# A change to a kernel

A Trainium2 kernel in raw Bass. Each change is traced through the code before it is run; then its result is given, and at the end why.

## The inputs

From the reference program:

~~~python
kernel_name = 'mk_lm_tower_d2_tok_ids256_r4_bc803a'
~~~

The reference program's inputs, by name, type and shape:

~~~text
x: int32 [8, 1024]
itok_BS_0_99998: int32 [8, 1024]
L0_tok_weight: float32 [25000, 64]
L0_attn_Wq: float32 [64, 64]
L0_attn_bq: float32 [64]
L0_attn_Wk: float32 [64, 64]
L0_attn_bk: float32 [64]
L0_attn_Wv: float32 [64, 64]
L0_attn_bv: float32 [64]
L0_attn_Wg: float32 [64, 192]
L0_attn_bg: float32 [192]
L0_attn_input_bias: float32 [64]
L0_attn_norm_scale: float32 [64]
L0_ffn_Wq_pk: float32 [64, 512]
L0_ffn_pk_keys: float32 [2, 64, 8, 32]
L0_ffn_Wq: float32 [64, 512]
L0_ffn_keys_table: float32 [32768, 64]
L0_ffn_values_table: float32 [32768, 64]
L0_ffn_Wo: float32 [512, 64]
L1_attn_Wq: float32 [64, 64]
L1_attn_bq: float32 [64]
L1_attn_Wk: float32 [64, 64]
L1_attn_bk: float32 [64]
L1_attn_Wv: float32 [64, 64]
L1_attn_bv: float32 [64]
L1_attn_Wf: float32 [64, 64]
L1_attn_bf: float32 [64]
L1_attn_Wi: float32 [64, 64]
L1_attn_bi: float32 [64]
L1_attn_Wo: float32 [64, 64]
L1_attn_bo: float32 [64]
L1_ffn_router_w: float32 [8, 64]
L1_ffn_w1: float32 [8, 64, 64]
L1_ffn_b1: float32 [8, 64]
L1_ffn_w2: float32 [8, 64, 64]
L1_ffn_b2: float32 [8, 64]
~~~

## The kernel

This version passes the check below. Parts that the changes do not touch are left out, as marked.

~~~python
from contextlib import ExitStack
import concourse.bass as bass
from concourse import mybir
from concourse.alu_op_type import AluOpType as ALU
F32 = mybir.dt.float32
BF16 = mybir.dt.bfloat16
I32 = mybir.dt.int32
U32 = mybir.dt.uint32
ACT = mybir.ActivationFunctionType
AX = mybir.AxisListType.X
P = 128
D = 64
BATCH, SEQ = 8, 1024
TILES = BATCH * SEQ // P
ROW_TILES = SEQ // P
HEADS = 8
PAIRS = HEADS // 2
TOPK = 16
# ... lines 19 to 21 left out
HALF = D // 2
GROUPS = HALF // 2
# ... lines 24 to 32 stand in the diff
LOTS = [(0, 1, 16), (1, 1, 8), (2, 2, 5), (4, 4, 3), (8, 8, 1)]
STARTS = [0]
# ... lines 35 to 38 left out
def wait(eng, sem, value):
    if not isinstance(value, int) or value > 0:
        eng.wait_ge(sem, value)
class Parts:
    pass
class Steps:
    def __init__(self, eng, sem, done, total):
        self.eng, self.sem, self.done, self.total, self.n = eng, sem, done, total, 0
    def link(self, ins):
# ... lines 48 to 53 stand in the diff
          router, up, down, down_bias, out):
    V = tok_w.shape[0]
    ctx = ExitStack()
    with ctx:
        def sb(name, shape, dt=F32):
            return ctx.enter_context(nc.sbuf_tensor(name, shape, dt))
        def ps(name, shape, dt=F32):
            return ctx.enter_context(nc.psum_tensor(name, shape, dt))
        def sem(name):
# ... lines 63 to 70 stand in the diff
        starts = sb("starts", [P, TOPK], BF16)
        start_steps = sb("start_steps", [P, TOPK], BF16)
        count16 = sb("count16", [P, TOPK], BF16)
# ... lines 74 to 103 left out
        absf, expf, lnf = sb("absf", [D, P]), sb("expf", [D, P]), sb("lnf", [D, P])
# ... lines 105 to 107 left out
        osig = sb("osig", [P, D])
# ... lines 109 to 128 left out
        wt = [sb(f"wt{p}", [P, HEADS, TOPK]) for p in range(2)]
        qs = [sb(f"qs{p}", [P, PAIRS, P]) for p in range(2)]
        got = sb("got", [P, RING, TOPK, 2 * D])
        ktmp = sb("ktmp", [P, 2 * D])
        kt = sb("kt", [P, PAIRS, SEQ])
        vc = sb("vc", [P, ROW_TILES * HEADS * D])
        nmax = sb("nmax", [P, HEADS])
        rsum = sb("rsum", [P, HEADS])
        rrec = sb("rrec", [P, HEADS])
        pr = sb("pr", [P, SEQ])
        prt = sb("prt", [P, ROW_TILES, P])
# ... lines 140 to 153 left out
        hid_t = sb("hid_t", [P, 4, P])
        comb_t = sb("comb_t", [EXPERTS, P])
# ... lines 156 to 162 stand in the diff
        weighed, states = sb("weighed", [P, 2, 2, P]), sb("states", [P, HALF, P])
        den, den_rec = sb("den", [P, 1]), sb("den_rec", [P, 1])
        def layer(n):
            s = Parts()
# ... lines 167 to 172 stand in the diff
            s.w, s.y, s.den, s.dr = weighed, states, den, den_rec
            s.proj, s.gated = sem(f"proj_ps{n}"), sem(f"gates_begun{n}")
            s.gates_ready, s.nq_ready = sem(f"gates_ready{n}"), sem(f"nq_ready{n}")
            s.spread, s.scanned = sem(f"spread_ps{n}"), sem(f"scanned{n}")
            s.yq_ready, s.hraw = sem(f"yq_ready{n}"), sem(f"read_out_ps{n}")
# ... lines 178 to 188 left out
        s_const_pool = sem("const_pool")
# ... lines 190 to 201 left out
        s_fr = sem("front_steps")
# ... lines 203 to 209 left out
        s_tk = sem("topk_steps")
        s_idx = sem("idx_ready")
# ... lines 212 to 218 stand in the diff
        s_kt = sem("kt_stored")
        s_sc = sem("scores_ps_full")
        s_nm = sem("max_ready")
        s_nms = sem("max_steps")
        s_p = sem("probs_ready")
        s_pps = sem("probs_t_ps")
        s_pt = sem("probs_t")
# ... lines 226 to 248 left out
        block = ctx.enter_context(nc.Block())
        def tile_loop(eng, front, heads, tail, heads_first=False):
# ... lines 251 to 281 stand in the diff
            sp.dma_start(ids[:, 1, :], itok_ids).then_inc(s_ids, 16)
            loads = [(w0_sb[:, :], w0), (ib_sb[:, :], input_bias), (ns_sb[:, :], norm_scale.broadcast_to([P, D])),
# ... lines 284 to 287 left out
            for dst, src in loads:
                sp.dma_start(dst, src).then_inc(s_w, 16)
# ... lines 290 to 294 left out
            def store(t):
                sp.wait_ge(s_yout, t + 1)
                sp.dma_start(out[bass.ts(t, P), :], y_out[:, :]).then_inc(s_out, 16)
# ... lines 298 to 300 left out
            sp.wait_ge(s_out, 16 * TILES)
        N_LOADS = 16 * (12 + 16)
        @block.gpsimd
        def _(pool):
            pool.memset(ident[:, :], 0.0)
            pool.memset(causal[:, :], 0.0)
            pool.memset(row_sel[:, :, :, :], 0.0).then_inc(s_const_pool, 1)
            pool.wait_ge(s_const_pool, 1)
# ... lines 309 to 318 stand in the diff
                own_wait()
                for n in range(2):
                    pool.indirect_dma_start(emb[:, n, :], None, tok_w,
                                            bass.IndirectOffsetOnAxis(ap=tok_idx[:, n:n + 1], axis=0)
                                            ).then_inc(s_tok, 16)
            def gather_head(h, t, p):
                if not isinstance(t, int) or HEADS * t + h >= RING:
                    pool.wait_ge(s_kv, HEADS * t + h + 1 - RING)
                    own_wait()
                for r in range(TOPK):
                    n = h * TOPK + r
                    pool.indirect_dma_start(got[:, h % RING, r, :], None, kv_table,
                                            bass.IndirectOffsetOnAxis(ap=idx[p][:, n:n + 1], axis=0)
# ... lines 332 to 346 stand in the diff
            dve.memset(pkk_sb[:, :, :], 0.0).then_inc(s_const_dve, 1)
            dve.memset(half_sel[:, :], 0.0)
            dve.memset(ones_col[:, :], 1.0)
            for a in range(TOPK):
# ... lines 351 to 361 left out
                dve.memset(padded[:, :], 0.0)
            dve.memset(mx[:, :], 0.0)
# ... lines 364 to 371 stand in the diff
            dve.memset(half_sel[0:D, 0:1], 1.0)
            dve.memset(half_sel[D:P, 1:2], 1.0)
            dve.memset(keep[:, :].rearrange("p (b j) -> p b j", j=ROW_TILES)[:, :, 0:1], 0.0)
# ... lines 375 to 377 left out
            dve.tensor_tensor(differ[:, :], idf[:, 0, :], idf[:, 1, :], ALU.not_equal)
            dve.tensor_scalar(neg[:, :, :], idf[:, :, :], 0.0, float(V), ALU.is_lt, ALU.mult).then_inc(s_start, 1)
# ... lines 380 to 382 left out
            dve.tensor_scalar(rows[:, :, 0:TILES], idf[:, :, :], 0.0, float(V - 1), ALU.max, ALU.min
# ... lines 384 to 390 stand in the diff
            def own_wait():
                dve.sem_inc(s_turn_dve, 1)
            def ask_root(r, x, scale, add):
                dve.tensor_scalar(r.v[:, :], x, scale, add, ALU.mult, ALU.add).then_inc(r.asked, 1)
            def inverse_root(st, r, done):
                dve.wait_ge(r.guess, done)
# ... lines 397 to 411 left out
            def recur(s, g0, t, st):
                banks = [s.wide[g][:, :].rearrange("p (i a n) -> p i a n", i=2, a=2) for g in range(2)]
                for g in (g0, g0 + 1):
                    dve.wait_ge(s.spread, GROUPS * t + g + 1)
                    st.link(dve.tensor_tensor(s.w[:, g % 2, :, :], banks[g % 2][:, :, 1, :],
                                              s.k2[:, None, :].broadcast_to([P, 2, P]), ALU.mult))
                    for i in range(2):
                        last = dve.tensor_tensor_scan(s.y[:, 2 * g + i, :], banks[g % 2][:, i, 0, :],
                                                      s.w[:, g % 2, i, :], s.mc0[:, 2 * g + i:2 * g + i + 1],
                                                      ALU.mult, ALU.add)
                    last.then_inc(s.scanned, 1)
                    if g % 4 == 3:
                        dve.wait_ge(s.scanned, GROUPS * t + g + 1)
                        a = slice(2 * (g - 3), 2 * (g + 1))
                        st.link(dve.tensor_copy(s.mc[:, a], s.y[:, a, P - 1]))
# ... lines 427 to 437 stand in the diff
                st.link(dve.tensor_tensor_scan(s.nst[:, 1:P + 1], s.gates[:, 0, :], s.ik[:, :], s.nst[:, 0:1],
                                               ALU.mult, ALU.add))
                dve.tensor_tensor(s.nq[:, :], s.nst[:, 1:P + 1], s.q2[0:D, :], ALU.mult).then_inc(s.nq_ready, 1)
            steps = Parts()
            def front(k, t, p):
                s = lay[0]
                x1_t = x1[:, bass.ds((t & 3) * D, D)]
                if k == 0:
                    steps.front = st = Steps(dve, s_fr, t, FRONT_STEPS)
                    dve.wait_ge(s_tok, 32 * (t + 1))
                    dve.scalar_tensor_tensor(out=x0[:, :], in0=emb[:, 1, :], scalar=differ[:, bass.ds(t, 1)],
                                             in1=emb[:, 0, :], op0=ALU.mult, op1=ALU.add).then_inc(s_tokused, 1)
                    dve.tensor_copy(tok_idx[:, :], rows[:, :, bass.ds(t + 1, 1)].rearrange("p a b -> p (a b)")
# ... lines 451 to 457 stand in the diff
                    dve.wait_ge(s.gated, t + 1)
                    st.link(dve.tensor_scalar(soft_in[:, :], soft_in[:, :], 1.0, None, ALU.add))
                    st.link(dve.reciprocal(li[:, :], soft_in[:, :]))
                    st.link(dve.tensor_scalar(li[:, :], li[:, :], -20.0, 10.0, ALU.mult, ALU.add))
                    st.link(dve.scalar_tensor_tensor(out=lf[:, :], in0=wide_f[1][0:D, 2 * P:3 * P], scalar=0.0,
                                                     in1=lnf[:, :], op0=ALU.max, op1=ALU.add))
                    st.link(dve.tensor_scalar(lf[:, :], lf[:, :], -1.0, None, ALU.mult))
                    st.link(dve.tensor_scalar(mx[:, 0:1], mx[:, P:P + 1], keep[0:D, bass.ds(t, 1)], None, ALU.mult))
                    st.link(dve.tensor_tensor_scan(mx[:, 1:P + 1], lf[:, :], li[:, :], mx[:, 0:1], ALU.add, ALU.max))
                    st.link(dve.tensor_tensor(fe[:, 0, :], lf[:, :], mx[:, 0:P], ALU.add))
                    dve.tensor_tensor(fe[:, 0, :], fe[:, 0, :], mx[:, 1:P + 1], ALU.subtract)
# ... lines 469 to 476 stand in the diff
                    st.link(dve.reciprocal(osig[:, :], osig[:, :]))
                if 6 <= k < 6 + GROUPS // 2:
                    recur(s, 2 * (k - 6), t, st)
                if k == 14:
# ... lines 481 to 487 stand in the diff
                    st.link(dve.tensor_tensor_reduce(sq[:, :], h0[:, :], h0[:, :], 1.0, 0.0, ALU.mult, ALU.add,
                                                     ss[:, :]))
                    ask_root(root_f, ss[:, :], 1.0 / D, 1e-8)
                if k == 15:
                    inverse_root(st, root_f, 3 * t + 2)
                    st.link(dve.scalar_tensor_tensor(out=h0[:, :], in0=h0[:, :], scalar=root_f.y[:, 0:1],
                                                     in1=ns_sb[:, :], op0=ALU.mult, op1=ALU.mult))
# ... lines 495 to 520 left out
            def topk(k, t, p):
                full = [P, HEADS, TOPK, TOPK]
                flat = [P, HEADS * TOPK, TOPK]
                hot_f = hot[:, :, :, :].rearrange("p h r a -> p (h r) a")
                hotv_f = hotv[:, :, :, :].rearrange("p h r a -> p (h r) a")
                if k == 0:
                    steps.topk = st = Steps(dve, s_tk, t, TOPK_STEPS)
# ... lines 528 to 534 stand in the diff
                    last.then_inc(s_top, 1)
                    dve.wait_ge(s_top, t + 1)
                    st.link(best8(8, sims_left))
                if k == 2:
                    st.link(best8_at(8, sims_left))
                    dve.tensor_copy(at_f[:, :, :], best_at[:, :, :])
                    for (a0, na, nb), at in zip(LOTS, [0, 16, 24, 34, 46]):
# ... lines 542 to 551 left out
                if k == 4:
                    st.link(final8(st, 8, cand_left))
                    dve.tensor_tensor(wt[p][:, :, :], fin[:, :, :], fin[:, :, 0:1].broadcast_to([P, HEADS, TOPK]),
                                      ALU.subtract).then_inc(s_wexp, 1)
# ... lines 556 to 571 left out
                if k == 7:
# ... lines 573 to 577 left out
                    dve.tensor_tensor(idx[p][:, :].rearrange("p (h r) -> p h r", h=HEADS), key0[:, :, :],
                                      head_base[:, :, None].broadcast_to([P, HEADS, TOPK]), ALU.add
                                      ).then_inc(s_idx, 1)
                if k == 8:
                    dve.wait_ge(s_wexpd, t + 1)
                    st.link(dve.tensor_reduce(wsum[:, :], wt[p][:, :, :], AX, ALU.add))
                    st.link(dve.reciprocal(wsum[:, :], wsum[:, :]))
# ... lines 585 to 607 stand in the diff
                    dve.wait_ge(s_os, n)
                    if h == 0:
                        wait(dve, s_atps, t)
                    dve.tensor_scalar(att[:, h * D:(h + 1) * D], score_ps[:, 0:D], rrec[:, h:h + 1], None,
                                      ALU.mult).then_inc(s_att, 1)
            def tail(k, t):
                s = lay[1]
                if k == 2:
                    steps.tail = st = Steps(dve, s_ts, t, TAIL_STEPS)
                    dve.wait_ge(s_wo, t + 1)
                    st.link(dve.tensor_tensor(x2[:, :], wide_t[1][:, 0:D], x1[:, bass.ds((t & 3) * D, D)], ALU.add))
# ... lines 619 to 633 stand in the diff
                    recur(s, 2 * (k - 7), t, st)
                if k == 15:
# ... lines 636 to 642 stand in the diff
                    st.link(dve.tensor_tensor(x3[:, :], wide_t[0][:, 0:D], x2[:, :], ALU.add))
# ... lines 644 to 648 left out
                if k == 20:
                    dve.wait_ge(s_up, t + 1)
                    st.link(dve.tensor_reduce(lmax[:, :], logit_ps, AX, ALU.max))
                    dve.tensor_scalar(lmax[:, :], lmax[:, :], -1.0, None, ALU.mult).then_inc(s_lm, 1)
                if k == 21:
# ... lines 654 to 667 left out
                    dve.scalar_tensor_tensor(out=combine[:, :], in0=probs[:, :], scalar=two_rec[:, 0:1],
                                             in1=chosen[:, :], op0=ALU.mult, op1=ALU.mult).then_inc(s_cmb, 1)
                    dve.wait_ge(s_cmb, t + 1)
                    dve.wait_ge(s_gelu, t + 1)
                    dve.tensor_tensor(hid[:, :, :], hid[:, :, :], combine[:, :, None].broadcast_to([P, EXPERTS, D]),
                                      ALU.mult).then_inc(s_hid, 1)
                if k == 23:
                    dve.wait_ge(s_y, t + 1)
# ... lines 676 to 682 stand in the diff
            act.wait_ge(s_const_dve, 2)
            def guess_root(r, done):
                act.wait_ge(r.asked, done)
                act.activation(r.l[:, :], r.v[:, :], ACT.Ln).then_inc(r.logged, 1)
                act.wait_ge(r.logged, done)
                act.activation(r.g[:, :], r.l[:, :], ACT.Exp, scale=-0.5).then_inc(r.guess, 1)
            def front(k, t, p):
# ... lines 690 to 692 left out
                if k == 2:
                    act.wait_ge(s_xtps, 2 * t + 1)
                    act.copy(xt0[0:D, :], wide_f[1][0:D, 0:P]).then_inc(s_xt, 1)
                if k == 3:
                    act.wait_ge(s.proj, t + 1)
                    i_ps, f_ps = wide_f[1][0:D, P:2 * P], wide_f[1][0:D, 2 * P:3 * P]
                    wait(act, s.yq_ready, QUARTERS * t)
                    act.activation(absf[:, :], f_ps, ACT.Abs).then_inc(s_act0, 1)
# ... lines 701 to 712 stand in the diff
                if k == 14:
# ... lines 714 to 716 left out
                if k == 17:
                    act.wait_ge(s_xtps, 2 * t + 2)
                    act.copy(xt2[:, :], wide_f[1][0:D, 0:P]).then_inc(s_xt, 1)
                if k == 18:
                    act.wait_ge(s_qpkps, t + 1)
                    act.copy(qpk[:, :, :].rearrange("p c n -> p (c n)"), wide_f[0][:, :]).then_inc(s_qpk, 1)
                if k == 19:
                    wait(act, s_top, t)
                    for c in range(2):
                        act.wait_ge(s_simps, 2 * t + c + 1)
                        act.copy(sims[:, HEADS * c:HEADS * (c + 1), :].rearrange("p h k -> p (h k)"),
                                 wide_f[c][:, :]).then_inc(s_sim, 1)
                if k == 20:
                    act.wait_ge(s_q, t + 1)
                    wait(act, s_sc, HEADS * (t - 1))
                    act.activation(qs[p][:, :, :].rearrange("p c n -> p (c n)"), wide_f[0][:, :], ACT.Copy,
                                   scale=D ** -0.5).then_inc(s_qs, 1)
# ... lines 734 to 767 stand in the diff
                    act.wait_ge(s_atps, t + 1)
                    act.copy(att_t[:, :, :].rearrange("p c n -> p (c n)"), wide_t[0][:, :]).then_inc(s_att_t, 1)
                if k == 2:
                    guess_root(root_t, 2 * t + 1)
                if k == 4:
                    act.wait_ge(s_xtps_t, 3 * t + 1)
                    act.copy(xt3[0:D, :], wide_t[0][0:D, 0:P]).then_inc(s_xt_t, 1)
                if k == 5:
# ... lines 776 to 779 left out
                    act.copy(s.q2[:, :], wide_t[0][:, P:2 * P]).then_inc(s.gated, 1)
                if k == 16:
                    act.wait_ge(s_xtps_t, 3 * t + 2)
                    act.copy(ht[0:D, :], wide_t[1][0:D, 0:P]).then_inc(s_xt_t, 1)
                if k == 17:
                    guess_root(root_t, 2 * t + 2)
                if k == 19:
                    act.wait_ge(s_xtps_t, 3 * t + 3)
                    act.copy(xt4[0:D, :], wide_t[1][0:D, 0:P]).then_inc(s_xt_t, 1)
# ... lines 789 to 794 left out
                if k == 22:
                    act.wait_ge(s_hps, t + 1)
                    act.copy(comb_t[:, :], wide_t[1][0:EXPERTS, 0:P])
                    act.copy(hid_t[:, :, :].rearrange("p c n -> p (c n)"), wide_t[0][:, :]).then_inc(s_hidt, 1)
            tile_loop(act, front, heads, tail)
# ... lines 800 to 823 stand in the diff
                    pe.wait_ge(s_xn, 2 * t + (1 if k == 1 else 2))
                    pe.transpose(wide_f[1][:, 0:P], xn_f[:, :], ident[:, :]).then_inc(s_xtps, 1)
                if k == 2:
                    pe.wait_ge(s_xt, 2 * t + 1)
                    wait(pe, s_qs, t)
                    for c in (0, P):
                        pe.matmul(wide_f[0][:, c:c + P], w0_sb[:, c:c + P], xt0[:, :], start=True, stop=True)
                    pe.matmul(wide_f[0][:, 2 * P:2 * P + D], xt0[:, :], w0_sb[:, 2 * P:2 * P + D],
                              start=True, stop=True)
                    for n in range(3):
                        last = pe.matmul(wide_f[1][0:D, n * P:(n + 1) * P],
                                         w0_sb[:, 2 * P + D * (n + 1):2 * P + D * (n + 2)], xt0[:, :],
                                         start=True, stop=True)
                    last.then_inc(s.proj, 1)
                if k == 5:
# ... lines 839 to 846 stand in the diff
                        last = pe.matmul(wide_f[0][:, c * P:(c + 1) * P], wqpk_sb[:, c * P:(c + 1) * P], xt2[:, :],
                                         start=True, stop=True)
                    last.then_inc(s_qpkps, 1)
                if k == 18:
                    pe.wait_ge(s_qpk, t + 1)
                    for c in range(4):
                        last = pe.matmul(wide_f[c // 2][:, 256 * (c % 2):256 * (c % 2 + 1)], qpk[:, c, :],
                                         pkk_sb[:, c, :], start=True, stop=True)
                        if c % 2:
                            last.then_inc(s_simps, 1)
                if k == 19:
                    pe.wait_ge(s_sim, 2 * (t + 1))
                    for c in range(PAIRS):
# ... lines 860 to 882 stand in the diff
                    return
                c, half = h // 2, slice(D * (h % 2), D * (h % 2 + 1))
                if part == 0:
                    pe.wait_ge(s_kt, PAIRS * t + c + 1)
# ... lines 887 to 910 stand in the diff
                if k == 0:
                    pe.wait_ge(s_att, HEADS * (t + 1))
                    wait(pe, s_hidt, t)
                    for c in range(PAIRS):
                        last = pe.transpose(wide_t[0][:, c * P:(c + 1) * P], att[:, c * P:(c + 1) * P], ident[:, :])
                    last.then_inc(s_atps, 1)
                if k == 1:
                    pe.wait_ge(s_att_t, t + 1)
                    wait(pe, s_yout, t)
# ... lines 920 to 923 left out
                if k == 3:
                    pe.wait_ge(s_xnt, 2 * t + 1)
                    pe.transpose(wide_t[0][:, 0:P], xn_t[:, :], ident[:, :]).then_inc(s_xtps_t, 1)
# ... lines 927 to 935 left out
                if k == 6:
# ... lines 937 to 944 stand in the diff
                if k == 16:
                    pe.wait_ge(s_xt_t, 3 * t + 2)
                    pe.matmul(wide_t[0][:, 0:D], ht[:, :], wo1_sb[:, :], start=True, stop=True).then_inc(s_wo1, 1)
                if k == 18:
                    pe.wait_ge(s_xnt, 2 * t + 2)
                    pe.transpose(wide_t[1][:, 0:P], xn_t[:, :], ident[:, :]).then_inc(s_xtps_t, 1)
# ... lines 951 to 968 left out
            tile_loop(pe, front, heads, tail, heads_first=True)
def kernel(**a):
    import numpy as np
    import concourse.bacc as bacc
    from concourse.bass_utils import run_bass_kernel_spmd
    a = {k: np.asarray(v) for k, v in a.items()}
    row = lambda w, b: np.concatenate([w, b[None, :]], axis=0)
    def ids(v):
        return np.ascontiguousarray(v.reshape(TILES, P).T)
    k0, q0 = (row(a[f"L0_attn_W{n}"], a[f"L0_attn_b{n}"]) for n in "kq")
    v0, g0 = row(a["L0_attn_Wv"], a["L0_attn_bv"]), row(a["L0_attn_Wg"], a["L0_attn_bg"])
    k1, q1, i1, f1 = (row(a[f"L1_attn_W{n}"].T, a[f"L1_attn_b{n}"]) for n in "kqif")
    feeds = {
        "x_ids": ids(a["x"]), "itok_ids": ids(a["itok_BS_0_99998"]), "tok_w": a["L0_tok_weight"],
        "w0": np.concatenate([k0, k0, q0, q0, g0[:, 2 * D:], v0, g0[:, :2 * D]], axis=1),
        "input_bias": a["L0_attn_input_bias"].reshape(D, 1), "norm_scale": a["L0_attn_norm_scale"].reshape(1, D),
        "wqpk": a["L0_ffn_Wq_pk"],
        "pk_keys": a["L0_ffn_pk_keys"].transpose(0, 2, 3, 1).reshape(2 * HEADS, DIM_KEY, NUM_KEYS),
# ... lines 987 to 1005 left out
~~~

## The check

Each version is built for the chip and then run in the instruction-level simulator with its race detector on. The run must end, and the outputs must be finite and agree with the reference within bounds. A version can fail by a data race, a semaphore race, a deadlock, NaN or inf, wrong values, a read of memory that it has not written, or a refusal by the build. The simulator fills memory that was never written with NaN and refuses most reads of bytes that still belong to an earlier tile.

## Change 1, to the kernel above

~~~diff
--- before.py
+++ after.py
@@ -24,9 +24,12 @@
 QUARTERS = 4
 TICKS = 32
 HEAD_TICKS = TICKS // HEADS
+EARLY = 12
+EMBED_AT = 16
 TAIL_AT = 8
-ATTEND = 8
+ATTEND = 10
 RING = 4
+ACT_FROM = 8
 EPS = 1e-5
 LOWEST = -3.0e38
 MASKED = -1.0e30
@@ -48,6 +51,9 @@
         self.n += 1
         ins.then_inc(self.sem, 1)
         self.eng.wait_ge(self.sem, self.done * self.total + self.n)
+    def at(self, done):
+        self.done = done
+        return self
     def close(self):
         assert self.n == self.total, (self.n, self.total)
 def tower(nc, x_ids, itok_ids, tok_w, w0, input_bias, norm_scale, wqpk, pk_keys, wq, kv_table, wo, w1, wo1,
@@ -63,8 +69,8 @@
             return ctx.enter_context(nc.semaphore(name))
         ident = sb("ident", [P, P])
         ident_b = sb("ident_b", [P, P], BF16)
-        causal = sb("causal", [P, 2 * SEQ - P], BF16)
-        row_sel = sb("row_sel", [D, HALF, 2, D])
+        causal = sb("causal", [P, P], BF16)
+        row_sel = sb("row_sel", [P, HALF, 2, D], BF16)
         half_sel = sb("half_sel", [P, 2])
         ones_col = sb("ones_col", [D, 1])
         keep = sb("keep", [P, TILES])
@@ -156,7 +162,8 @@
         res = sb("res", [P, D])
         y_out = sb("y_out", [P, D])
         score_ps = ps("score_ps", [P, SEQ])
-        head_ps = [ps(f"head_ps{s}", [P, 512]) for s in range(2)]
+        head_ps = ps("head_ps", [P, 512])
+        read_ps = ps("read_ps", [P, 512])
         wide_f = [ps(f"wide_f{s}", [P, 512]) for s in range(2)]
         wide_t = [ps(f"wide_t{s}", [P, 512]) for s in range(2)]
         logit_ps = wide_t[1][:, 256:256 + EXPERTS]
@@ -167,6 +174,10 @@
             s.wide = (wide_f, wide_t)[n]
             s.k2, s.q2 = sb(f"k2_{n}", [P, P]), sb(f"q2_{n}", [P, P])
             s.gates = sb(f"gates{n}", [D, 3, P])
+            s.rest = sb(f"gates_rest{n}", [D, 2, P])
+            s.top = sb(f"gates_top{n}", [P, 2, P], BF16)
+            s.middle = sb(f"gates_middle{n}", [D, 2, P], BF16)
+            s.low = sb(f"gates_low{n}", [D, 2, P], BF16)
             s.ik = sb(f"ik{n}", [D, P])
             s.nst, s.nq = sb(f"nst{n}", [D, P + 1]), sb(f"nq{n}", [D, P])
             s.mc, s.mc0 = sb(f"mc{n}", [P, HALF]), sb(f"mc0_{n}", [P, HALF])
@@ -212,7 +223,8 @@
         s_got = [sem(f"rows_in{h}") for h in range(HEADS)]
         s_q = sem("q_ps")
         s_qs = sem("q_scaled")
-        s_gw = sem("rows_weighted")
+        s_gw = sem("rows_weighted_dve")
+        s_gwa = sem("rows_weighted_act")
         s_kv = sem("kv_summed")
         s_kvc = sem("kv_copied")
         s_ktps = sem("kt_ps_full")
@@ -251,31 +263,34 @@
             def there(t):
                 return not isinstance(t, int) or 0 <= t < TILES
             def background(k, t, p):
-                if there(t + 1):
-                    front(k, t + 1, 1 - p)
+                if there(t + 1) and k < TICKS - EARLY:
+                    front(k + EARLY, t + 1, 1 - p)
+                if there(t + 2) and k >= TICKS - EARLY:
+                    front(k + EARLY - TICKS, t + 2, p)
                 if k >= TAIL_AT and there(t - 1):
                     tail(k - TAIL_AT, t - 1)
-            def foreground(k, t, p):
+            def foreground(k, t, j):
                 if there(t - 1):
-                    heads(k + TICKS, t - 1, 1 - p)
+                    heads(k + TICKS, t - 1, (j - 1) % ROW_TILES)
                 if there(t):
-                    heads(k, t, p)
-            def tile(t, p):
+                    heads(k, t, j)
+            def tile(t, j):
                 for k in range(TICKS):
                     if heads_first:
-                        foreground(k, t, p)
-                    background(k, t, p)
+                        foreground(k, t, j)
+                    background(k, t, j % 2)
                     if not heads_first:
-                        foreground(k, t, p)
-            tile(-1, 1)
-            tile(0, 0)
-            tile(1, 1)
-            with eng.Fori(0, (TILES - 4) // 2) as i:
-                tile(2 * i + 2, 0)
-                tile(2 * i + 3, 1)
-            tile(TILES - 2, 0)
-            tile(TILES - 1, 1)
-            tile(TILES, 0)
+                        foreground(k, t, j)
+            for t in (-2, -1, 0, 1):
+                tile(t, t % ROW_TILES)
+            at = eng.alloc_register("tile")
+            with eng.Fori(0, BATCH - 1) as b:
+                for n in range(ROW_TILES):
+                    eng.reg_mov(at, ROW_TILES * b + n + 2)
+                    t = eng.snap(at, min_val=n + 2, max_val=TILES - 2 * ROW_TILES + n + 2)
+                    tile(t, (n + 2) % ROW_TILES)
+            for t in range(TILES - ROW_TILES + 2, TILES + 1):
+                tile(t, t % ROW_TILES)
         @block.sync
         def _(sp):
             sp.dma_start(ids[:, 0, :], x_ids).then_inc(s_ids, 16)
@@ -309,10 +324,12 @@
             pool.affine_select(out=ident[:, :], in_=ident[:, :], compare_op=ALU.not_equal, fill=1.0, base=0,
                                pattern=[[-1, P]], channel_multiplier=1)
             pool.affine_select(out=causal[:, :], in_=causal[:, :], compare_op=ALU.is_ge, fill=MASKED,
-                               base=SEQ - P, pattern=[[-1, 2 * SEQ - P]], channel_multiplier=1)
-            pool.affine_select(out=row_sel[:, :, :, :], in_=row_sel[:, :, :, :], compare_op=ALU.not_equal,
-                               fill=1.0, base=0, pattern=[[-1, HALF], [-HALF, 2], [0, D]],
-                               channel_multiplier=1).then_inc(s_const_pool, 1)
+                               base=0, pattern=[[-1, P]], channel_multiplier=1)
+            for part in range(2):
+                pool.affine_select(out=row_sel[:, :, :, :], in_=row_sel[:, :, :, :], compare_op=ALU.not_equal,
+                                   fill=1.0, base=-D * part, pattern=[[-1, HALF], [-HALF, 2], [0, D]],
+                                   channel_multiplier=1).then_inc(s_const_pool, 1)
+                pool.wait_ge(s_const_pool, 2 + part)
             def embedding(t):
                 pool.wait_ge(s_tokidx, t + 1)
                 wait(pool, s_tokused, t)
@@ -332,15 +349,16 @@
                                             ).then_inc(s_got[h], 16)
             def own_wait():
                 pool.sem_inc(s_turn_pool, 1)
-            def heads(k, t, p):
+            def heads(k, t, j):
+                if k == EMBED_AT and (not isinstance(t, int) or t + 2 < TILES):
+                    embedding(t + 2)
                 if k == 0:
-                    if not isinstance(t, int) or t + 1 < TILES:
-                        embedding(t + 1)
                     pool.wait_ge(s_idx, t + 1)
                     own_wait()
                 if k < TICKS and k % HEAD_TICKS == 0:
-                    gather_head(k // HEAD_TICKS, t, p)
+                    gather_head(k // HEAD_TICKS, t, j % 2)
             embedding(0)
+            embedding(1)
             tile_loop(pool, lambda k, t, p: None, heads, lambda k, t: None)
         @block.vector
         def _(dve):
@@ -364,8 +382,6 @@
             for s in lay:
                 dve.memset(s.mc[:, :], 0.0)
                 dve.memset(s.nst[:, :], 0.0)
-            dve.memset(kt[:, :, :], 0.0)
-            dve.memset(vc[:, :], 0.0)
             dve.memset(keep[:, :], 1.0)
             dve.memset(rows[:, :, :], 0).then_inc(s_start, 1)
             dve.wait_ge(s_start, 1)
@@ -384,7 +400,7 @@
                               ).then_inc(s_start, 1)
             dve.wait_ge(s_start, 5)
             dve.tensor_copy(tok_idx[:, :], rows[:, :, 0]).then_inc(s_tokidx, 1)
-            dve.wait_ge(s_const_pool, 2)
+            dve.wait_ge(s_const_pool, 3)
             dve.tensor_copy(ident_b[:, :], ident[:, :])
             dve.wait_ge(s_w, N_LOADS)
             dve.tensor_scalar(ib5_sb[:, :], ib_sb[:, :], 0.2, None, ALU.mult).then_inc(s_const_dve, 1)
@@ -427,11 +443,19 @@
                         dve.tensor_tensor(s.y[:, a, :], s.y[:, a, :], s.q2[:, None, :].broadcast_to([P, 8, P]),
                                           ALU.mult).then_inc(s.yq_ready, 1)
             def magnitude(s, st, least):
-                st.link(dve.tensor_copy(s.den[:, :], s.wide[0][:, D:D + 1]))
+                st.link(dve.tensor_copy(s.den[:, :], read_ps[:, D:D + 1]))
                 st.link(dve.scalar_tensor_tensor(out=s.den[:, :], in0=s.den[:, :], scalar=-1.0, in1=s.den[:, :],
                                                  op0=ALU.mult, op1=ALU.max))
                 st.link(dve.tensor_scalar(s.den[:, :], s.den[:, :], least, None, ALU.max))
                 st.link(dve.reciprocal(s.dr[:, :], s.den[:, :]))
+            def split_gates(s, st):
+                g = s.gates[:, 0:2, :]
+                st.link(dve.tensor_copy(s.top[0:D, :, :], g))
+                st.link(dve.tensor_tensor(s.rest[:, :, :], g, s.top[0:D, :, :], ALU.subtract))
+                st.link(dve.tensor_copy(s.middle[:, :, :], s.rest[:, :, :]))
+                dve.tensor_copy(s.top[D:P, :, :], s.middle[:, :, :])
+                dve.tensor_tensor(s.low[:, :, :], s.rest[:, :, :], s.middle[:, :, :], ALU.subtract
+                                  ).then_inc(s.gates_ready, 1)
             def normaliser(s, t, st):
                 st.link(dve.tensor_tensor(s.ik[:, :], s.gates[:, 2, :], s.k2[0:D, :], ALU.mult))
                 st.link(dve.tensor_scalar(s.nst[:, 0:1], s.nst[:, P:P + 1], keep[0:D, bass.ds(t, 1)], None, ALU.mult))
@@ -451,7 +475,7 @@
                                     ).then_inc(s_tokidx, 1)
                     dve.wait_ge(s_tokused, t + 1)
                     moments(st, x0[:, :], stat_f, mv_f, root_f)
-                st = steps.front
+                st = steps.front.at(t)
                 if k == 1:
                     layer_norm(st, x0[:, :], xn_f[:, 0:D], mv_f, root_f, 3 * t + 1).then_inc(s_xn, 1)
                 if k == 4:
@@ -469,8 +493,8 @@
                     dve.tensor_tensor(fe[:, 1, :], li[:, :], mx[:, 1:P + 1], ALU.subtract).then_inc(s_fe, 1)
                 if k == 5:
                     dve.wait_ge(s_fi, t + 1)
-                    dve.tensor_tensor(s.gates[:, 1, :], s.gates[:, 2, :], wide_f[1][0:D, 0:P], ALU.mult
-                                      ).then_inc(s.gates_ready, 1)
+                    st.link(dve.tensor_tensor(s.gates[:, 1, :], s.gates[:, 2, :], wide_f[1][0:D, 0:P], ALU.mult))
+                    split_gates(s, st)
                     normaliser(s, t, st)
                     carry_state(s, t, st)
                     st.link(dve.tensor_scalar(osig[:, :], osig[:, :], 1.0, None, ALU.add))
@@ -481,7 +505,7 @@
                     dve.wait_ge(s.hraw, t + 1)
                     magnitude(s, st, 1e-6)
                     st.link(dve.scalar_tensor_tensor(out=h0[:, :].rearrange("p (a i) -> p a i", a=2),
-                                                     in0=s.wide[0][:, 0:D].rearrange("p (i a) -> p a i", a=2),
+                                                     in0=read_ps[:, 0:D].rearrange("p (i a) -> p a i", a=2),
                                                      scalar=s.dr[:, 0:1],
                                                      in1=osig[:, :].rearrange("p (a i) -> p a i", a=2),
                                                      op0=ALU.mult, op1=ALU.mult))
@@ -528,7 +552,7 @@
                     dve.wait_ge(s_sim, 2 * (t + 1))
                     st.link(best8(0, sims))
                     best8_at(0, sims)
-                st = steps.topk
+                st = steps.topk.at(t)
                 if k == 1:
                     for n in range(2 * HEADS):
                         last = dve.match_replace(sims_left[:, n, :], best[:, n, 0:8], sims[:, n, :], LOWEST)
@@ -585,23 +609,23 @@
                     st.link(dve.tensor_tensor(wt[p][:, :, :], wt[p][:, :, :],
                                               wsum[:, :, None].broadcast_to([P, HEADS, TOPK]), ALU.mult))
                     st.close()
-            FRONT_STEPS, TOPK_STEPS = 55, 22
-            def heads(k, t, p):
+            FRONT_STEPS, TOPK_STEPS = 59, 22
+            def heads(k, t, j):
+                p, keys = j % 2, P * (j + 1)
                 if k < TICKS and k % HEAD_TICKS == 0:
                     h = k // HEAD_TICKS
                     dve.wait_ge(s_got[h], 16 * TOPK * (t + 1))
-                    dve.tensor_tensor(got[:, h % RING, :, :], got[:, h % RING, :, :],
-                                      wt[p][:, h, :, None].broadcast_to([P, TOPK, 2 * D]), ALU.mult
+                    dve.tensor_tensor(got[:, h % RING, 0:ACT_FROM, :], got[:, h % RING, 0:ACT_FROM, :],
+                                      wt[p][:, h, 0:ACT_FROM, None].broadcast_to([P, ACT_FROM, 2 * D]), ALU.mult
                                       ).then_inc(s_gw, 1)
                 h, part = divmod(k - ATTEND, HEAD_TICKS)
-                if part == 1 and 0 <= h < HEADS:
+                if part == 0 and 0 <= h < HEADS:
                     n = HEADS * t + h + 1
                     dve.wait_ge(s_sc, n)
-                    dve.tensor_reduce(nmax[:, h:h + 1], score_ps[:, :], AX, ALU.max).then_inc(s_nms, 1)
+                    dve.tensor_reduce(nmax[:, h:h + 1], score_ps[:, 0:keys], AX, ALU.max).then_inc(s_nms, 1)
                     dve.wait_ge(s_nms, n)
                     dve.tensor_scalar(nmax[:, h:h + 1], nmax[:, h:h + 1], -1.0, None, ALU.mult).then_inc(s_nm, 1)
-                if part == 0 and 1 <= h <= HEADS:
-                    h -= 1
+                if part == 2 and 0 <= h < HEADS:
                     n = HEADS * t + h + 1
                     dve.wait_ge(s_o, n)
                     dve.reciprocal(rrec[:, h:h + 1], rsum[:, h:h + 1]).then_inc(s_os, 1)
@@ -619,15 +643,15 @@
                     moments(st, x2[:, :], stat_t, mv_t, root_t)
                 if k < 3:
                     return
-                st = steps.tail
+                st = steps.tail.at(t)
                 if k == 3:
                     layer_norm(st, x2[:, :], xn_t[:, 0:D], mv_t, root_t, 2 * t + 1).then_inc(s_xnt, 1)
                 if k == 6:
                     dve.wait_ge(s.gated, t + 1)
                     st.link(dve.tensor_scalar(s.gates[:, 0, :], s.gates[:, 0, :], 1.0, None, ALU.add))
                     st.link(dve.reciprocal(s.gates[:, 0, :], s.gates[:, 0, :]))
-                    dve.tensor_tensor(s.gates[:, 1, :], s.gates[:, 2, :], s.q2[0:D, :], ALU.mult
-                                      ).then_inc(s.gates_ready, 1)
+                    st.link(dve.tensor_tensor(s.gates[:, 1, :], s.gates[:, 2, :], s.q2[0:D, :], ALU.mult))
+                    split_gates(s, st)
                     normaliser(s, t, st)
                     carry_state(s, t, st)
                 if 7 <= k < 7 + GROUPS // 2:
@@ -636,7 +660,7 @@
                     dve.wait_ge(s.hraw, t + 1)
                     magnitude(s, st, 1.0)
                     dve.tensor_scalar(h_pad[:, 0:D].rearrange("p (a i) -> p a i", a=2),
-                                      s.wide[0][:, 0:D].rearrange("p (i a) -> p a i", a=2), s.dr[:, 0:1], None,
+                                      read_ps[:, 0:D].rearrange("p (i a) -> p a i", a=2), s.dr[:, 0:1], None,
                                       ALU.mult).then_inc(s_h1, 1)
                 if k == 17:
                     dve.wait_ge(s_wo1, t + 1)
@@ -676,7 +700,7 @@
                     wait(dve, s_out, 16 * t)
                     dve.tensor_tensor(y_out[:, :], res[:, :], wide_t[1][:, 0:D], ALU.add).then_inc(s_yout, 1)
                     st.close()
-            TAIL_STEPS = 51
+            TAIL_STEPS = 55
             tile_loop(dve, front, heads, tail)
         @block.scalar
         def _(act):
@@ -701,12 +725,11 @@
                     act.activation(soft_in[:, :], i_ps, ACT.Exp, bias=ib5_sb[:, 0:1], scale=0.2)
                     act.wait_ge(s_act0, 2 * t + 1)
                     act.activation(expf[:, :], absf[:, :], ACT.Exp, scale=-1.0).then_inc(s_act0, 1)
+                    act.activation(osig[:, :], wide_f[0][:, 2 * P:2 * P + D], ACT.Exp, scale=-1.0)
                     act.activation(s.k2[:, :], wide_f[0][:, 0:P], ACT.Copy, scale=D ** -0.5)
+                    act.copy(s.q2[:, :], wide_f[0][:, P:2 * P])
                     act.wait_ge(s_act0, 2 * t + 2)
-                    act.activation(lnf[:, :], expf[:, :], ACT.Ln, bias=1.0)
-                    act.copy(s.q2[:, :], wide_f[0][:, P:2 * P])
-                    act.activation(osig[:, :], wide_f[0][:, 2 * P:2 * P + D], ACT.Exp, scale=-1.0
-                                   ).then_inc(s.gated, 1)
+                    act.activation(lnf[:, :], expf[:, :], ACT.Ln, bias=1.0).then_inc(s.gated, 1)
                 if k == 4:
                     act.wait_ge(s_fe, t + 1)
                     act.activation(s.gates[:, 0:3:2, :], fe[:, :, :], ACT.Exp).then_inc(s_fi, 1)
@@ -734,34 +757,40 @@
                 if k == 24:
                     act.wait_ge(s_wexp, t + 1)
                     act.activation(wt[p][:, :, :], wt[p][:, :, :], ACT.Exp).then_inc(s_wexpd, 1)
-            def heads(k, t, p):
-                j = t & (ROW_TILES - 1)
+            def heads(k, t, j):
+                p, keys = j % 2, P * (j + 1)
                 h, part = divmod(k, HEAD_TICKS)
-                if h < HEADS and part == 2:
-                    n = HEADS * t + h + 1
+                n = HEADS * t + h + 1
+                if h < HEADS and part == 0:
+                    act.wait_ge(s_got[h], 16 * TOPK * (t + 1))
+                    for r in range(ACT_FROM, TOPK):
+                        row = got[:, h % RING, r, :]
+                        last = act.activation(row, row, ACT.Copy, scale=wt[p][:, h, r:r + 1])
+                    last.then_inc(s_gwa, 1)
+                if h < HEADS and part == 3:
                     act.wait_ge(s_kv, n)
                     if h % 2 == 0:
                         wait(act, s_ktps, PAIRS * t + h // 2)
-                    act.copy(ktmp[:, (h % 2) * D:(h % 2 + 1) * D], head_ps[h % 2][:, 0:D]).then_inc(s_kvc, 1)
+                    act.copy(ktmp[:, (h % 2) * D:(h % 2 + 1) * D], head_ps[:, 0:D]).then_inc(s_kvc, 1)
                     if not isinstance(t, int) or t > 0:
                         act.wait_ge(s_o, n - HEADS)
-                    act.copy(vc[:, bass.ds(j * (HEADS * D) + h * D, D)], head_ps[h % 2][:, D:2 * D]
+                    act.copy(vc[:, (j * HEADS + h) * D:(j * HEADS + h + 1) * D], head_ps[:, D:2 * D]
                              ).then_inc(s_kvc, 1)
-                if h < HEADS and part == 3 and h % 2 == 1:
-                    c = h // 2
+                if part == 0 and h in (2, 4, 6, 8):
+                    c = h // 2 - 1
                     act.wait_ge(s_ktps, PAIRS * t + c + 1)
                     if not isinstance(t, int) or t > 0:
-                        act.wait_ge(s_sc, HEADS * (t - 1) + h + 1)
-                    act.copy(kt[:, c, bass.ds(j * P, P)], head_ps[1][:, P:2 * P]).then_inc(s_kt, 1)
+                        act.wait_ge(s_sc, HEADS * (t - 1) + h)
+                    act.copy(kt[:, c, j * P:(j + 1) * P], head_ps[:, P:2 * P]).then_inc(s_kt, 1)
                 h, part = divmod(k - ATTEND, HEAD_TICKS)
                 n = HEADS * t + h + 1
+                if 0 <= h < HEADS and part == 0:
+                    act.wait_ge(s_nm, n)
+                    act.activation(pr[:, 0:keys], score_ps[:, 0:keys], ACT.Exp, bias=nmax[:, h:h + 1],
+                                   accum_out=rsum[:, h:h + 1]).then_inc(s_p, 1)
                 if 0 <= h < HEADS and part == 1:
-                    act.wait_ge(s_nm, n)
-                    act.activation(pr[:, :], score_ps[:, :], ACT.Exp, bias=nmax[:, h:h + 1],
-                                   accum_out=rsum[:, h:h + 1]).then_inc(s_p, 1)
-                if 0 <= h < HEADS and part == 3:
                     act.wait_ge(s_pps, n)
-                    act.copy(prt[:, :, :].rearrange("p k n -> p (k n)"), score_ps[:, :]).then_inc(s_pt, 1)
+                    act.copy(prt[:, 0:j + 1, :].rearrange("p k n -> p (k n)"), score_ps[:, 0:keys]).then_inc(s_pt, 1)
             def tail(k, t):
                 s = lay[1]
                 if k == 1:
@@ -800,24 +829,27 @@
         @block.tensor
         def _(pe):
             pe.wait_ge(s_w, N_LOADS)
-            pe.wait_ge(s_const_pool, 2)
+            pe.wait_ge(s_const_pool, 3)
             pe.wait_ge(s_const_dve, 2)
             def spread(s, g0, t):
                 for g in (g0, g0 + 1):
                     if g >= 2:
                         pe.wait_ge(s.scanned, GROUPS * t + g - 1)
                     for i in range(2):
-                        last = pe.matmul(s.wide[g % 2][:, 2 * P * i:2 * P * (i + 1)],
-                                         row_sel[:, 2 * g + i, :, :].rearrange("c a d -> c (a d)"),
-                                         s.gates[:, 0:2, :].rearrange("c a n -> c (a n)"), start=True, stop=True)
+                        dst = s.wide[g % 2][:, 2 * P * i:2 * P * (i + 1)]
+                        pe.matmul(dst, row_sel[:, 2 * g + i, :, :].rearrange("c a d -> c (a d)"),
+                                  s.top[:, :, :].rearrange("c a n -> c (a n)"), start=True, stop=False)
+                        last = pe.matmul(dst, row_sel[0:D, 2 * g + i, :, :].rearrange("c a d -> c (a d)"),
+                                         s.low[:, :, :].rearrange("c a n -> c (a n)"), start=False, stop=True)
                     last.then_inc(s.spread, 1)
-            def read_out(s, t):
-                pe.wait_ge(s.yq_ready, QUARTERS * (t + 1))
-                pe.wait_ge(s.nq_ready, t + 1)
-                for i in range(HALF):
-                    pe.matmul(s.wide[0][:, 2 * i:2 * i + 2], s.y[:, i, :], half_sel[:, :], start=True, stop=True)
-                pe.matmul(s.wide[0][:, D:D + 1], s.nq[:, :], ones_col[:, :], start=True, stop=True
-                          ).then_inc(s.hraw, 1)
+            def read_out(s, u, t):
+                pe.wait_ge(s.yq_ready, QUARTERS * t + u + 1)
+                for i in range(HALF // QUARTERS * u, HALF // QUARTERS * (u + 1)):
+                    pe.matmul(read_ps[:, 2 * i:2 * i + 2], s.y[:, i, :], half_sel[:, :], start=True, stop=True)
+                if u == QUARTERS - 1:
+                    pe.wait_ge(s.nq_ready, t + 1)
+                    pe.matmul(read_ps[:, D:D + 1], s.nq[:, :], ones_col[:, :], start=True, stop=True
+                              ).then_inc(s.hraw, 1)
             def front(k, t, p):
                 s = lay[0]
                 if k in (1, 16):
@@ -839,8 +871,8 @@
                     pe.wait_ge(s.gates_ready, t + 1)
                 if 5 <= k < 5 + GROUPS // 2:
                     spread(s, 2 * (k - 5), t)
-                if k == 13:
-                    read_out(s, t)
+                if 6 <= k < 6 + GROUPS // 2 and k % 2:
+                    read_out(s, (k - 6) // 2, t)
                 if k == 17:
                     pe.wait_ge(s_xt, 2 * t + 2)
                     for c in range(4):
@@ -860,23 +892,24 @@
                         last = pe.matmul(wide_f[0][:, c * P:(c + 1) * P], wq_sb[:, c * P:(c + 1) * P], xt2[:, :],
                                          start=True, stop=True)
                     last.then_inc(s_q, 1)
-            def heads(k, t, p):
-                j = t & (ROW_TILES - 1)
+            def heads(k, t, j):
+                p, diagonal = j % 2, slice(P * j, P * (j + 1))
                 h, part = divmod(k, HEAD_TICKS)
                 n = HEADS * t + h + 1
-                if h < HEADS and part == 1:
-                    pe.wait_ge(s_gw, n)
-                    if h % 2 == 0:
-                        wait(pe, s_kvc, 2 * (n - 2))
-                    else:
+                if h < HEADS and part in (1, 3):
+                    pe.wait_ge(s_gw if part == 1 else s_gwa, n)
+                    if part == 1 and h % 2 == 0:
                         wait(pe, s_kt, PAIRS * t + h // 2)
-                    for r in range(TOPK):
-                        last = pe.matmul(head_ps[h % 2][:, 0:P], ident[:, :], got[:, h % RING, r, :],
+                    if part == 1 and h % 2 == 1:
+                        pe.wait_ge(s_kvc, 2 * (n - 1))
+                    for r in range(0, ACT_FROM) if part == 1 else range(ACT_FROM, TOPK):
+                        last = pe.matmul(head_ps[:, 0:P], ident[:, :], got[:, h % RING, r, :],
                                          start=(r == 0), stop=(r == TOPK - 1))
-                    last.then_inc(s_kv, 1)
-                if h < HEADS and part == 2 and h % 2 == 1:
-                    pe.wait_ge(s_kvc, 2 * n)
-                    pe.transpose(head_ps[1][:, P:2 * P], ktmp[:, :], ident[:, :]).then_inc(s_ktps, 1)
+                    if part == 3:
+                        last.then_inc(s_kv, 1)
+                if part == 0 and h in (2, 4, 6, 8):
+                    pe.wait_ge(s_kvc, 2 * (n - 1))
+                    pe.transpose(head_ps[:, P:2 * P], ktmp[:, :], ident[:, :]).then_inc(s_ktps, 1)
                 h, part = divmod(k - ATTEND, HEAD_TICKS)
                 n = HEADS * t + h + 1
                 if not 0 <= h < HEADS:
@@ -887,24 +920,24 @@
                     if h == 0:
                         pe.wait_ge(s_qs, t + 1)
                     wait(pe, s_att, n - 1)
-                    for b in range(2):
-                        dst = score_ps[:, 512 * b:512 * (b + 1)]
-                        pe.matmul(dst, ident_b[:, :], causal[:, bass.ds(SEQ - P + 512 * b - P * j, 512)],
-                                  start=True, stop=False)
-                        last = pe.matmul(dst, qs[p][half, c, :], kt[half, c, 512 * b:512 * (b + 1)],
-                                         start=False, stop=True)
+                    q = qs[p][half, c, :]
+                    for lo in range(0, P * j, 512):
+                        hi = min(lo + 512, P * j)
+                        pe.matmul(score_ps[:, lo:hi], q, kt[half, c, lo:hi], start=True, stop=True)
+                    pe.matmul(score_ps[:, diagonal], ident_b[:, :], causal[:, :], start=True, stop=False)
+                    last = pe.matmul(score_ps[:, diagonal], q, kt[half, c, diagonal], start=False, stop=True)
                     last.then_inc(s_sc, 1)
-                if part == 2:
+                if part == 1:
                     pe.wait_ge(s_p, n)
-                    for b in range(ROW_TILES):
+                    for b in range(j + 1):
                         last = pe.transpose(score_ps[:, b * P:(b + 1) * P], pr[:, b * P:(b + 1) * P], ident[:, :])
                     last.then_inc(s_pps, 1)
-                if part == 3:
+                if part == 2:
                     pe.wait_ge(s_pt, n)
-                    for b in range(ROW_TILES):
+                    for b in range(j + 1):
                         v = b * HEADS * D + h * D
                         last = pe.matmul(score_ps[:, 0:D], prt[:, b, :], vc[:, v:v + D],
-                                         start=(b == 0), stop=(b == ROW_TILES - 1))
+                                         start=(b == 0), stop=(b == j))
                     last.then_inc(s_o, 1)
             def tail(k, t):
                 s = lay[1]
@@ -937,8 +970,8 @@
                     pe.wait_ge(s.gates_ready, t + 1)
                 if 6 <= k < 6 + GROUPS // 2:
                     spread(s, 2 * (k - 6), t)
-                if k == 14:
-                    read_out(s, t)
+                if 7 <= k < 7 + GROUPS // 2 and k % 2 == 0:
+                    read_out(s, (k - 7) // 2, t)
                 if k == 15:
                     pe.wait_ge(s_h1, t + 1)
                     pe.transpose(wide_t[1][:, 0:P], h_pad[:, :], ident[:, :]).then_inc(s_xtps_t, 1)
~~~

### Trace

1. Hunks in order.
 - Constants: `EARLY = 12`, `EMBED_AT = 16`, `ATTEND = 10`, `ACT_FROM = 8`; `Steps.at`.
 - Buffers: `causal` becomes [P, P]; `row_sel` becomes [P, 32, 2, 64] bf16; one `head_ps` and a shared `read_ps`; per-layer `rest`, `top`, `middle`, `low`; new `s_gwa`.
 - Loop: front split over two tiles, static `j`, body of eight tiles.
 - Pool: two selects for `row_sel`, embedding two tiles ahead.
 - DVE: `kt`/`vc` memsets gone, `split_gates`, step totals 59 and 55, shorter key ranges.
 - ACT: half the row weighting, moved copies.
 - PE: bf16 spread in two matmuls, read-out in quarters, split kv group, causal-only scores.

2. Space. `score_ps` 2 banks + `head_ps` 1 + `read_ps` 1 + `wide_f` 2 + `wide_t` 2 = 8, exactly PSUM. SBUF: splits add 2560 bytes per layer, 5120 in all; `row_sel` falls 16384 to 8192 and `causal` 3840 to 256. Net use falls.

3. Loop. Static tiles -2..1; `8b + n + 2` for b 0..6, n 0..7 gives 2..57; then 58..64. At n=7 the maximum is 64-16+9 = 57. `(n + 2) % 8` equals t mod 8. Front of u starts at tile u-2, k=20, and continues from tile u-1, k=0 with step 12; `1 - p` and `p` both give u's parity. `Steps` carries Python count n across the tile edge, and `.at(t)` renews the base. The loop body begins and ends at the same front phase, so counts repeat.

4. Step totals. Front k=5 newly links the gates product and three lines of `split_gates`: +4, 55 to 59. Tail likewise 51 to 55. Both agree.

5. Constants. `s_const_pool`: memset 1, select parts 2 and 3, each waited; consumers wait 3. Part 0 puts ones at c = i + 32a; base -64 puts them at c = 64 + i + 32a. So `top` rows 0..63 (high) and 64..127 (middle) both reach the output, and `low` uses rows 0..63. Three bf16 pieces hold nearly all of an fp32 value; products with 1.0 accumulate in fp32. Each destination of 256 columns opens and closes before the next start in that bank. `top[D:P]` is copied before the `low` subtract that carries `gates_ready`, on DVE's FIFO queue, and `middle` is linked first.

6. Does shared `read_ps` collide? Front quarters run at front k=7,9,11,13, tile ticks 27,29,31 and next tile's 1; DVE reads at tick 2. Tail quarters run at tail k=8,10,12,14, ticks 16..22; DVE reads at 23. Before tick 27 PE passes `pe.wait_ge(s_h1, t + 1)`, incremented by the DVE op that reads `read_ps`. Before tick 16 PE passes `pe.wait_ge(s_xn, ... 2)` at front k=16, which DVE issues after its k=14 reads. Closed both ways.

7. Quarters. Group 3 finishes at DVE front k=7, giving `yq_ready` 4t+1; PE u=0 reads y slots 0..7 at k=7, after spreading groups 4 and 5. Those spreads need only groups 0..3 scanned. u=3 at k=13 needs group 15, DVE k=13. `states` is shared by the layers, but DVE waits `s.hraw` at k=14 or tail k=15 before the other layer scans. No cycle.

8. Head bank. Group h opens at part 1 (r 0..7) and adds r 8..15 at part 3. What touches the bank between? The transpose is at part 0 with even h, after `s_kvc` 2(n-1), so no `first_mm` clear falls inside an open group, the hazard the Trainium skill's PSUM page describes. At part 1, even h waits `s_kt` PAIRS*t+h/2 (the ACT copy, queued after both kv copies); odd h waits `s_kvc` 2(n-1). Head 8 part 0 falls in the next tile's tick 0, before head 0 part 1, whose `s_kt` target covers it.

9. Does ACT read `wt` before DVE normalises it? `s_got` depends on `s_idx` at topk k=7, while the normalising multiply is topk k=8, so `s_got` alone does not order it. That multiply is linked, so DVE goes no further until it completes. For tile 0, ACT first passes front(1) k=2: `s_xtps` from PE, which waited `s_xn`, issued by DVE in front(1) k=1, after front(0)'s topk. That chain holds at every tile but the last, which no next front follows; there ACT's `s_nm` waits of tile 62 from tick 18 on follow the same linked multiply. For reuse, DVE passes `s_sc` of head 7 at the next tile's tick 6, which depends on `s_kt` pair 3, queued behind ACT's last `wt` read. Closed transitively.

10. `got` rows: DVE 0..7, ACT 8..15, disjoint; both wait `s_got[h]`. PE waits `s_gw` then `s_gwa`; Pool regathers after `s_kv`, raised at part 3 only. A [P,1] `scale` is a legal ACTIVATE operand on the skill's ScalarE page.

11. Attention without memsets. j=0: only the diagonal, `kt[..., 0:128]`, stored this tile. j=5: 0:512, 512:640, diagonal 640:768; all within one bank each, all stored in this batch. `causal` keeps channel - column >= 0. `pr`, `prt` and `vc` are read only for blocks 0..j, which were written. `kt` store for pair c waits `s_sc` 8(t-1)+2c+2, covering both heads' earlier reads; `vc` waits `s_o` n-8. Each PSUM handover goes `s_sc`, `s_nm`, `s_p`, `s_pps`, `s_pt`, `s_o`, `s_att`.

12. Deadlock. PE foreground runs first, so a same-tick wait on others would be dangerous. Scores at 10+4h need `s_kt` from tick 8+8c and `s_att` from tick 8+4h; transposes need `s_p` from one tick earlier; the output needs `s_pt` from one earlier; kv needs weights one or three ticks earlier. All are earlier ticks. ACT and DVE wait on PE foreground of the same tick, which precedes PE background.

13. Embeddings. `embedding(1)` waits `s_tokidx` 2 and `s_tokused` 1, both from front(0) at tile -2 tick 20, needing only `embedding(0)`. `embedding(t + 2)` at tick 16 needs front(t+1) k=0 from tile t-1 tick 20, and serves front(t+2) at tick 20. Guard stops at 63.

14. Moved ACT lines: `gated` now follows `lnf`, with `osig` and `q2` ahead of it on the same queue. `osig`'s former reader precedes `s_xn`, hence `s.proj`.

15. No fault was found. The riskiest access is ACT's read of `wt`, closed by the linked normalise and the `s_xn`/`s_xtps` chain (at the last tile, the `s_nm` waits). Residual risk lies in left-out lines and in how the builder takes the register tile number. The forecast is a pass.

Verdict before the run: it passes the check (chance of passing: 79 in 100).

### Result

The version passed the check.

## Why change 1 passed

A near version failed with a data race:

~~~text
RaceCondition: Single-core race (core 0)
READ(weighed) without proper synchronization with prior op WRITE(weighed) which is DVE instruction #4283, but this READ is only synchronized with DVE instructions through #4280.
Prior Instruction I-8564 : DVE TensorTensor wait:S[spread_ps0]>=R[DVE_tmp_8561] out=[dt.float32@weighed_set:[[512, 128], [1, 256]]] in=[dt.float32@wide_f0_set+128:[[512, 128], [256, 2], [1, 128]], dt.float32@k2_0_set:[[128, 128], [0, 2], [1, 128]]] op=AluOpType.mult  update:S[front_steps]++1
[cut]
~~~

From that version to this one:

~~~diff
--- before.py
+++ after.py
@@ -11,5 +11,5 @@
 P = 128
 D = 64
-BATCH, SEQ = 3, 1024
+BATCH, SEQ = 8, 1024
 TILES = BATCH * SEQ // P
 ROW_TILES = SEQ // P
@@ -52,4 +52,7 @@
         ins.then_inc(self.sem, 1)
         self.eng.wait_ge(self.sem, self.done * self.total + self.n)
+    def at(self, done):
+        self.done = done
+        return self
     def close(self):
         assert self.n == self.total, (self.n, self.total)
@@ -281,7 +284,9 @@
             for t in (-2, -1, 0, 1):
                 tile(t, t % ROW_TILES)
+            at = eng.alloc_register("tile")
             with eng.Fori(0, BATCH - 1) as b:
                 for n in range(ROW_TILES):
-                    t = eng.snap(ROW_TILES * b + n + 2, min_val=n + 2, max_val=TILES - 2 * ROW_TILES + n + 2)
+                    eng.reg_mov(at, ROW_TILES * b + n + 2)
+                    t = eng.snap(at, min_val=n + 2, max_val=TILES - 2 * ROW_TILES + n + 2)
                     tile(t, (n + 2) % ROW_TILES)
             for t in range(TILES - ROW_TILES + 2, TILES + 1):
@@ -471,5 +476,5 @@
                     dve.wait_ge(s_tokused, t + 1)
                     moments(st, x0[:, :], stat_f, mv_f, root_f)
-                st = steps.front
+                st = steps.front.at(t)
                 if k == 1:
                     layer_norm(st, x0[:, :], xn_f[:, 0:D], mv_f, root_f, 3 * t + 1).then_inc(s_xn, 1)
@@ -548,5 +553,5 @@
                     st.link(best8(0, sims))
                     best8_at(0, sims)
-                st = steps.topk
+                st = steps.topk.at(t)
                 if k == 1:
                     for n in range(2 * HEADS):
@@ -639,5 +644,5 @@
                 if k < 3:
                     return
-                st = steps.tail
+                st = steps.tail.at(t)
                 if k == 3:
                     layer_norm(st, x2[:, :], xn_t[:, 0:D], mv_t, root_t, 2 * t + 1).then_inc(s_xnt, 1)
@@ -1003,5 +1008,5 @@
     row = lambda w, b: np.concatenate([w, b[None, :]], axis=0)
     def ids(v):
-        return np.ascontiguousarray(v.reshape(64, P)[:TILES].T)
+        return np.ascontiguousarray(v.reshape(TILES, P).T)
     k0, q0 = (row(a[f"L0_attn_W{n}"], a[f"L0_attn_b{n}"]) for n in "kq")
     v0, g0 = row(a["L0_attn_Wv"], a["L0_attn_bv"]), row(a["L0_attn_Wg"], a["L0_attn_bg"])
~~~

The easiest place to break was the front's step count, because `EARLY = 12` makes one front cross a tile edge. `front(k + EARLY - TICKS, t + 2, p)` creates `Steps(dve, s_fr, t, FRONT_STEPS)` at k = 0. Front k = 12 onward, including `recur` at k = 12 and 13, runs in the next tile.

The first tile of the loop body therefore inherits the object that the static tile 1 made for front 3. Without renewal, `self.done` stays the constant 3 in that tile's code. On the second trip that tile continues front 11, yet waits for 3 × 59 = 177 plus the step number instead of 11 × 59 = 649 plus it. Such a wait is already met and orders nothing. `st = steps.front.at(t)` renews the base.

The near version lacks `at`. Its message fits: the unsynchronised write of `weighed` is the `recur` multiply, with `update:S[front_steps]++1` and a register-valued `spread_ps0` wait. The message does not print the reader; it is likely the following scan. The near version also had `BATCH` 3, which still gives the loop two trips, and snapped the loop tile without `reg_mov`; neither difference was run alone, so their share is open.

The rule comes from the code and the message: on a step semaphore that only grows, a wait meant to prove a step of the current tile must use the current tile's base.

On a chip. No chip run of this version is shown, and a pass in the simulator leaves that open.

The trace in hindsight. The forecast was right. Step 3 decided it: "`.at(t)` renews the base", with n carried over the tile edge and the loop starting and ending at the same front phase. It did not work out what a stale base would do. The recounts hold: 59 and 55 steps, 5120 bytes of splits, eight PSUM banks, tiles 2..57 in the loop. Step 9 rested on left-out lines for where `topk` is called, though front(0) must end by tick 19, before front(1) k = 1 at tick 21. The result settles, for the simulator, step 15's doubt about the register tile number and step 9's doubt about `wt`.

To carry over. When a change makes one tile's work cross the edge of a runtime loop, check every Python object carried over that edge: a base captured before the loop becomes a constant inside it, and its semaphore waits are already met on later trips.
